# A change to a kernel

A Trainium2 kernel in raw Bass for eight cores. Each change is traced through the code before it is run; then its result is given, and at the end why.

## The inputs

From the reference program:

~~~python
kernel_name = 'mk_prb_d1_jaxref_1024_a4d800'
def setup_inputs(seed: int = 0):
    np.random.seed(seed)
    _w = jnp.asarray
    def _L0_attn_setup():
        import jax, jax.numpy as jnp
        import numpy as np
        B, S, H = (2, 8192, 1024)
        NUM_HEADS = 16
        HEAD_DIM = H // NUM_HEADS
        KERNEL = 7
        DILATION = 1
        SCALE = 1.0 / np.sqrt(HEAD_DIM)
        key = jax.random.key(seed)
        ks = jax.random.split(key, 9)
        init = 0.02
        return {'hidden_states': jax.random.normal(ks[0], (B, S, H), dtype=jnp.float32), 'w_q': jax.random.normal(ks[1], (H, H), dtype=jnp.float32) * init, 'b_q': jnp.zeros((H,), dtype=jnp.float32), 'w_k': jax.random.normal(ks[2], (H, H), dtype=jnp.float32) * init, 'b_k': jnp.zeros((H,), dtype=jnp.float32), 'w_v': jax.random.normal(ks[3], (H, H), dtype=jnp.float32) * init, 'b_v': jnp.zeros((H,), dtype=jnp.float32), 'w_o': jax.random.normal(ks[4], (H, H), dtype=jnp.float32) * init, 'b_o': jnp.zeros((H,), dtype=jnp.float32)}
    _L0_attn_in = _L0_attn_setup()
    def _L0_ffn_setup():
        import jax, jax.numpy as jnp
        import numpy as np
        EPS = 1e-05
        @jax.custom_vjp
        def ste_quantize(w):
            scale = jnp.maximum(jnp.mean(jnp.abs(w)), EPS)
            return jnp.clip(jnp.round(w / scale), -1.0, 1.0)
        def _ste_fwd(w):
            return (ste_quantize(w), None)
        def _ste_bwd(_, g):
            return (g,)
        ste_quantize.defvjp(_ste_fwd, _ste_bwd)
        key = jax.random.key(seed)
        k1, k2 = jax.random.split(key)
        x = jax.random.normal(k1, (8, 8192, 1024), dtype=jnp.float32)
        weight = jax.random.normal(k2, (1024, 1024), dtype=jnp.float32) * 0.02
        return {'x': x, 'weight': weight}
    _L0_ffn_in = _L0_ffn_setup()
    _d = {
        "L0_attn_hidden_states": _L0_attn_in["hidden_states"],
        "L0_attn_w_q": _L0_attn_in["w_q"],
        "L0_attn_b_q": _L0_attn_in["b_q"],
        "L0_attn_w_k": _L0_attn_in["w_k"],
        "L0_attn_b_k": _L0_attn_in["b_k"],
        "L0_attn_w_v": _L0_attn_in["w_v"],
        "L0_attn_b_v": _L0_attn_in["b_v"],
        "L0_attn_w_o": _L0_attn_in["w_o"],
        "L0_attn_b_o": _L0_attn_in["b_o"],
        "L0_ffn_weight": _L0_ffn_in["weight"],
    }
    _x0 = _d["L0_attn_hidden_states"]
    _d["L0_attn_hidden_states"] = jax.random.normal(jax.random.fold_in(jax.random.key(seed), 1), (2, 16384, 1024), dtype=_x0.dtype)
    del _x0
    return _d
~~~

## The kernel

This version passes the check below.

~~~python
import contextlib
import ml_dtypes
import numpy as np
import concourse.bass as bass
import concourse.mybir as mybir
from concourse.bass_utils import run_bass_kernel_spmd
F32 = mybir.dt.float32
BF16 = mybir.dt.bfloat16
AF = mybir.ActivationFunctionType
ALU = mybir.AluOpType
AX = mybir.AxisListType
H = 1024
NH = 16
NC = 8
OWN = 4096
TQ = 122
KW = 128
NW = 34
BW = 4
NB = (NW + BW - 1) // BW
BQ = BW * TQ
BK = BQ + KW - TQ
NL = 33
NO = OWN // KW
RT = 5
RC = RT * KW
AR = 2 * KW
ROWS = NL * KW
NEG = -1.0e30
def nwin(b):
    return min(BW, NW - BW * b)
def own_rows(i):
    return min(TQ, OWN - TQ * i)
def queries(b):
    return min(BQ, OWN - BQ * b)
def first_tile(b):
    return BQ * b // KW
def last_tile(b):
    return (TQ * (BW * b + nwin(b)) + KW - TQ - 1) // KW
def out_block(t):
    return min(b for b in range(NB) if first_tile(b) <= t and t + 1 <= last_tile(b))
def out_step(t):
    return (KW * t + KW - 1) // TQ
class Queues:
    def __init__(self):
        self.items = {e: [] for e in ("sync", "gpsimd", "tensor", "vector", "scalar")}
        self.count = {}
        self.point = {}
        self.seen = {e: {} for e in self.items}
    def do(self, eng, f, key=None):
        sem = None
        if key is not None:
            sem = eng
            self.count[sem] = self.count.get(sem, 0) + 1
            self.point[key] = (sem, self.count[sem])
        self.items[eng].append((f, sem, 1))
    def dma(self, eng, slot, f, key):
        self.count[slot] = self.count.get(slot, 0) + 16
        self.point[key] = (slot, self.count[slot])
        self.items[eng].append((f, slot, 16))
    def need(self, eng, *keys):
        for key in keys:
            sem, value = self.point[key]
            if self.seen[eng].get(sem, 0) < value:
                self.seen[eng][sem] = value
                self.items[eng].append((None, sem, value))
def build_program():
    nc = bass.Bass("TRN2", target_bir_lowering=False)
    x_h = nc.dram_tensor("x", [ROWS, H], F32, kind="ExternalInput").ap()
    w_h = {n: nc.dram_tensor(n, [H, H], F32, kind="ExternalInput").ap()
           for n in ("wq", "wk", "wv", "wo", "wft")}
    bias_h = nc.dram_tensor("bias", [128, 24], F32, kind="ExternalInput").ap()
    bo_h = nc.dram_tensor("bo", [128, H], F32, kind="ExternalInput").ap()
    id_h = nc.dram_tensor("idm", [128, 128], BF16, kind="ExternalInput").ap()
    mk_h = nc.dram_tensor("mk", [128, 3 * KW], F32, kind="ExternalInput").ap()
    out_h = nc.dram_tensor("out", [OWN, H], F32, kind="ExternalOutput").ap()
    q = Queues()
    NX, NR, NP = 3, 4, 3
    tile_of = {out_step(t): t for t in range(NO)}
    slots = (["cm", "cb", "ci", "bo"] + [f"{n}{k}{j}" for n in ("wq", "wk", "wv", "wo") for k in range(2) for j in range(2)] + [f"x{k}" for k in range(5)] + [f"r{k}" for k in range(NR)]
             + [f"o{k}" for k in range(NR)] + [f"t{k}{j}" for k in range(3) for j in range(RT)] + [f"te{k}" for k in range(2)]
             + [f"f{k}" for k in range(8)])
    with contextlib.ExitStack() as st:
        def sb(name, cols, dt):
            return st.enter_context(nc.sbuf_tensor(name, [128, cols], dt))
        def ps(name, cols=1024, dt=F32):
            return st.enter_context(nc.psum_tensor(name, [128, cols], dt))
        w_b = {n: sb(n + "_b", 8 * H, BF16) for n in ("wq", "wk", "wv", "wo", "wft")}
        xnt = [sb(f"xnt{k}", 8 * RC, BF16) for k in range(3)]
        qt = [sb(f"qt{k}", 8 * BQ + 8, BF16) for k in range(2)]
        kt = [sb(f"kt{k}", 8 * BK, BF16) for k in range(2)]
        v_sb = [sb(f"v{k}", H, BF16) for k in range(2)]
        x_sb = [sb(f"x{k}", H, F32) for k in range(NX)]
        xn = [sb(f"xn{k}", H, BF16) for k in range(2)]
        sm = [sb(f"sm{k}", 8 * KW, F32) for k in range(2)]
        en = [sb(f"en{k}", 8 * KW, BF16) for k in range(2)]
        et2 = sb("et", 2 * H, BF16)
        et = [et2[:, H * k:H * k + H] for k in range(2)]
        idm = sb("idm_sb", 128, BF16)
        att = sb("att", 8 * AR, BF16)
        xr = [sb(f"xr{k}", H, F32) for k in range(NR)]
        brow = sb("brow", H, F32)
        mk = sb("mk_sb", 3 * KW, F32)
        bias = sb("bias_sb", 24, F32)
        bq8 = sb("bq8", 8, F32)
        bvb = sb("bvb", 8 * 128, BF16)
        ones = sb("ones", 128, F32)
        cst = sb("cst", 4, F32)
        bst = [sb(f"bst{k}", 12, F32) for k in range(2)]
        mv = [sb(f"mv{k}", 4, F32) for k in range(2)]
        nmx = [sb(f"nmx{k}", 8, F32) for k in range(2)]
        den = [sb(f"den{k}", 8, F32) for k in range(2)]
        rec = [sb(f"rec{k}", 8, F32) for k in range(2)]
        wab = sb("wab", 16, F32)
        p_p, p_s, p_f = ps("p_p", 512 * NP), ps("p_s"), ps("p_f")
        p_a = ps("p_a", 512)
        p_t = [p_a[:, :].bitcast(BF16), p_f[:, 0:512].bitcast(BF16)]
        wf32 = ([xr[k][:, :] for k in range(NR)]
                + [xnt[2][:, 2 * H * k:2 * H * k + 2 * H].bitcast(F32) for k in range(2)]
                + [et2[:, :].bitcast(F32), att[:, :].bitcast(F32)])
        sems = {n: st.enter_context(nc.semaphore("s_" + n))
                for n in ["sync", "gpsimd", "tensor", "vector", "scalar"] + slots}
        block = st.enter_context(nc.Block())
        def rows_of(b, c, row, n):
            lo = c * RC + row - KW * first_tile(b)
            return xnt[b % 3][:, lo:lo + n]
        def weight_load(n, half, parts=(0, 1)):
            cols = slice(512 * half, 512 * half + 512)
            for k in parts:
                q.dma("gpsimd", f"{n}{half}{k}", lambda e, k=k: e.dma_start(
                    w_b[n][:, 4 * k * H:(4 * k + 4) * H].rearrange("p (c n) -> p c n", c=4, n=H)[:, :, cols],
                    w_h[n][512 * k:512 * k + 512, cols].rearrange("(c p) n -> p c n", c=4, p=128)),
                    ("w", n, half, k))
        def weight(n, half):
            return [("w", n, half, k) for k in range(2)]
        def constant_load():
            q.dma("sync", "cb", lambda e: e.dma_start(bias[:, :], bias_h[:, :]), "bias")
            q.dma("sync", "cm", lambda e: e.dma_start(mk[:, :], mk_h[:, :]), "mk")
        def consts():
            q.do("vector", lambda e: e.memset(ones[:, :], 1.0))
            q.do("vector", lambda e: e.memset(cst[:, 0:1], 1e-5))
            for k in range(2):
                q.do("vector", lambda e, k=k: e.memset(en[k][:, :], 0.0), "en0")
            for k in range(2):
                q.do("vector", lambda e, k=k: e.memset(qt[k][:, 8 * BQ:8 * BQ + 8], 0.0), "qt0")
            q.do("vector", lambda e: e.memset(cst[:, 1:2], -0.5), "cst")
        def bias_forms():
            q.need("vector", "bias")
            q.do("vector", lambda e: e.tensor_scalar_mul(bq8[:, :], bias[:, 0:8], 0.125), "bq8")
            q.do("vector", lambda e: e.tensor_copy(
                bvb[:, :].rearrange("p (c n) -> p c n", c=8, n=128),
                bias[:, 16:24][:, :, None].broadcast_to([128, 8, 128])), "bvb")
        def x_at(r):
            return {3: sm[0], 4: sm[1]}.get(r, x_sb[r % NX])
        def x_load(r):
            if r >= 5:
                q.need("sync", ("xn", {6: 0, 7: 1}.get(r, r - NX)))
            q.dma("sync", f"x{r % 5}", lambda e: e.dma_start(
                x_at(r)[:, :], x_h[KW * r:KW * r + KW, :]), ("x", r))
        def stats(r):
            xs, bs, m = x_at(r), bst[r % 2], mv[r % 2]
            q.need("vector", ("x", r), "cst")
            for k in range(2):
                q.do("vector", lambda e, k=k: e.bn_stats(
                    bs[:, 6 * k:6 * k + 6], xs[:, 512 * k:512 * k + 512]), ("bst", r, k))
            q.need("vector", ("bst", r, 1))
            if r >= 2:
                q.need("vector", ("xn", r - 2))
            q.do("vector", lambda e: e.bn_aggr(m[:, 0:2], bs[:, 0:12]), ("mv", r))
        def rstd(r):
            m = mv[r % 2]
            q.need("scalar", ("mv", r))
            q.do("scalar", lambda e: e.activation(
                m[:, 2:3], m[:, 1:2], AF.Ln, bias=cst[:, 0:1]), ("ln", r))
            q.need("scalar", ("ln", r))
            q.do("scalar", lambda e: e.activation(
                m[:, 3:4], m[:, 2:3], AF.Exp, scale=cst[:, 1:2]), ("rstd", r))
        def normalise(r):
            xs, m, xo = x_at(r), mv[r % 2], xn[r % 2]
            q.need("vector", ("rstd", r))
            if r >= 2:
                q.need("vector", *xn_read[r - 2])
            q.do("vector", lambda e: e.tensor_scalar(
                xo[:, :], xs[:, :], m[:, 0:1], m[:, 3:4], ALU.subtract, ALU.mult), ("xn", r))
        xn_read = {r: [] for r in range(NL)}
        def region_free(eng, b):
            if b == 2:
                q.need(eng, ("ternk", 4), ("ternk", 5))
            if b >= 3:
                t = max(t for t in range(NO) if out_block(t) == b - 3)
                q.need(eng, ("f", t), ("v", BW * (b - 3) + BW - 1), ("qk", b - 3))
        def region_at(b, r):
            lo = KW * (r - first_tile(b))
            return xnt[b % 3][:, :].rearrange("p (c n) -> p c n", c=8, n=RC)[:, :, lo:lo + KW]
        def xn_by_dma(b, r):
            q.need("sync", ("xn", r))
            region_free("sync", b)
            q.dma("sync", f"t{b % 3}{r - first_tile(b)}", lambda e: e.dma_start_transpose(region_at(b, r), xn[r % 2][:, :]),
                  ("xnt", b, r))
            xn_read[r].append(("xnt", b, r))
        t_last = {}
        def xn_by_pe(r, *blocks):
            q.need("tensor", ("xn", r), "idm")
            if r >= 2:
                q.need("tensor", t_last[r - 2])
            for c in range(8):
                q.do("tensor", lambda e, c=c: e.transpose(
                    p_t[r % 2][:, KW * c:KW * c + KW], xn[r % 2][:, 128 * c:128 * c + 128], idm[:, :]),
                    ("txn", r) if c == 7 else None)
            xn_read[r].append(("txn", r))
            for b in blocks:
                q.need("scalar", ("txn", r))
                q.do("scalar", lambda e, b=b: e.copy(
                    region_at(b, r), p_t[r % 2].rearrange("p (c n) -> p c n", c=8, n=KW)), ("xnt", b, r))
                t_last[r] = ("xnt", b, r)
        jobs = [0]
        def next_bank():
            n = jobs[0]
            jobs[0] += 1
            if n >= NP:
                q.need("tensor", ("pev", n - NP))
            return n, p_p[:, 512 * (n % NP):512 * (n % NP) + 512]
        def tiles_of(b):
            return range(first_tile(b), last_tile(b) + 1)
        def q_job(b, c):
            n, bank = next_bank()
            m = queries(b)
            q.need("tensor", *weight("wq", c // 4), *[("xnt", b, r) for r in tiles_of(b)])
            for k in range(8):
                q.do("tensor", lambda e, k=k: e.matmul(
                    bank[:, 0:m],
                    w_b["wq"][:, k * H + 128 * c:k * H + 128 * c + 128],
                    rows_of(b, k, BQ * b + 3, m),
                    start=(k == 0), stop=(k == 7)), ("pj", n) if k == 7 else None)
            q.need("scalar", ("pj", n), "bq8")
            if b >= 2:
                q.need("scalar", ("s", BW * (b - 2) + BW - 1, 1))
            q.do("scalar", lambda e: e.activation(
                qt[b % 2][:, c * BQ:c * BQ + m], bank[:, 0:m], AF.Identity,
                bias=bq8[:, c:c + 1], scale=0.125), ("pev", n))
            q.point[("q", b, c)] = q.point[("pev", n)]
        def k_job(b, c, by="vector"):
            n, bank = next_bank()
            m = queries(b) + KW - TQ
            q.need("tensor", *weight("wk", c // 4), *[("xnt", b, r) for r in tiles_of(b)])
            for k in range(8):
                q.do("tensor", lambda e, k=k: e.matmul(
                    bank[:, 0:m],
                    w_b["wk"][:, k * H + 128 * c:k * H + 128 * c + 128],
                    rows_of(b, k, BQ * b, m),
                    start=(k == 0), stop=(k == 7)), ("pj", n) if k == 7 else None)
            q.point[("qk", b)] = q.point[("pj", n)]
            q.need(by, ("pj", n), "bias")
            if b >= 2:
                q.need(by, ("s", BW * (b - 2) + BW - 1, 1))
            to = kt[b % 2][:, c * BK:c * BK + m]
            if by == "vector":
                q.do("vector", lambda e: e.tensor_scalar(
                    to, bank[:, 0:m], bias[:, 8 + c:9 + c], None, ALU.add), ("pev", n))
            else:
                q.do("scalar", lambda e: e.activation(
                    to, bank[:, 0:m], AF.Identity, bias=bias[:, 8 + c:9 + c]), ("pev", n))
            q.point[("k", b, c)] = q.point[("pev", n)]
        v_open = {}
        def v_job(i, jh):
            b, w = divmod(i, BW)
            n, bank = next_bank()
            q.need("tensor", *weight("wv", jh), *[("xnt", b, r) for r in tiles_of(b)])
            for k in range(8):
                q.do("tensor", lambda e, k=k: e.matmul(
                    bank, rows_of(b, k, TQ * i, KW),
                    w_b["wv"][:, k * H + 512 * jh:k * H + 512 * jh + 512],
                    start=(k == 0), stop=(k == 7)), ("pj", n) if k == 7 else None)
            if jh == 1:
                q.point[("v", i)] = q.point[("pj", n)]
            v_open[(i, jh)] = (n, bank)
        def v_evict(i, jh):
            n, bank = v_open.pop((i, jh))
            q.need("scalar", ("pj", n))
            if i >= 2:
                q.need("scalar", ("av", i - 2, 1))
            q.do("scalar", lambda e: e.copy(v_sb[i % 2][:, 512 * jh:512 * jh + 512], bank), ("pev", n))
            q.point[("vsb", i, jh)] = q.point[("pev", n)]
        def scores(i, hf):
            b, w = divmod(i, BW)
            q.need("tensor", "qt0")
            for c in range(4 * hf, 4 * hf + 4):
                q.need("tensor", ("q", b, min(c + 1, 7)), ("k", b, c))
            if i >= 1 or hf:
                q.need("tensor", ("sadd", i, 0) if hf else ("sadd", i - 1, 1))
            for c in range(4 * hf, 4 * hf + 4):
                for par in range(2):
                    col = 512 * par + KW * (c % 4)
                    rows = slice(64 * par, 64 * par + 64)
                    q.do("tensor", lambda e, c=c, col=col, rows=rows: e.matmul(
                        p_s[:, col:col + KW],
                        qt[b % 2][rows, c * BQ + w * TQ:c * BQ + w * TQ + KW],
                        kt[b % 2][rows, c * BK + w * TQ:c * BK + w * TQ + KW],
                        start=True, stop=True),
                        ("s", i, hf) if (c % 4 == 3 and par == 1) else None)
        def heads(t, n=TQ):
            return t[0:n, :].rearrange("p (h n) -> p h n", h=8, n=KW)
        def mask_max(i, hf):
            mt = 0 if i == 0 else (2 if i == NW - 1 else 1)
            q.need("vector", ("s", i, hf), "mk")
            if i >= 1:
                q.need("vector", ("en", i - 1, hf))
            q.do("vector", lambda e: e.tensor_tensor(
                heads(sm[hf]), heads(p_s),
                mk[0:TQ, KW * mt:KW * mt + KW][:, None, :].broadcast_to([TQ, 8, KW]),
                ALU.add), ("sadd", i, hf))
            q.need("vector", ("sadd", i, hf))
            if i >= 1:
                q.need("vector", ("exp", i - 1, hf))
            q.do("vector", lambda e: e.tensor_reduce(
                nmx[hf][0:TQ, :], heads(sm[hf]), AX.X, ALU.max, negate=True), ("nmx", i, hf))
        def exps(i, hf, of=range(8)):
            q.need("scalar", ("nmx", i, hf))
            if i >= 1:
                q.need("scalar", ("rec", i - 1, hf))
            for h in of:
                q.do("scalar", lambda e, h=h: e.activation(
                    sm[hf][0:TQ, KW * h:KW * h + KW], sm[hf][0:TQ, KW * h:KW * h + KW], AF.Exp,
                    bias=nmx[hf][0:TQ, h:h + 1], accum_out=den[hf][0:TQ, h:h + 1]),
                    ("exp", i, hf) if h == 7 else None)
        def weights(i, hf):
            q.need("vector", ("exp", i, hf))
            q.do("vector", lambda e: e.reciprocal(rec[hf][0:TQ, :], den[hf][0:TQ, :]), ("rec", i, hf))
            q.need("vector", ("rec", i, hf))
            if i >= 1:
                q.need("vector", ("et", i - 1, hf))
            else:
                q.need("vector", "en0")
            q.do("vector", lambda e: e.tensor_tensor(
                heads(en[hf]), heads(sm[hf]),
                rec[hf][0:TQ, :][:, :, None].broadcast_to([TQ, 8, KW]), ALU.mult), ("en", i, hf))
        def e_transpose(i, hf):
            q.need("sync", ("en", i, hf), ("av", i - 1, hf) if i >= 1 else ("ternk", 6))
            q.dma("sync", f"te{hf}", lambda e: e.dma_start_transpose(
                et[hf].rearrange("p (h n) -> p h n", h=8, n=KW), en[hf][:, :]), ("et", i, hf))
        def att_v(i, hf):
            q.need("tensor", ("et", i, hf), ("vsb", i, hf))
            if i >= 1 or hf:
                q.need("tensor", ("att", i, 0) if hf else ("att", i - 1, 1))
            for c in range(4):
                for par in range(2):
                    col, h = TQ * c, 4 * par + c
                    q.do("tensor", lambda e, c=4 * hf + c, par=par, col=col, h=h: e.matmul(
                        p_a[64 * par:64 * par + 64, col:col + TQ],
                        v_sb[i % 2][:, 128 * c + 64 * par:128 * c + 64 * par + 64],
                        et[hf][:, KW * h:KW * h + TQ],
                        start=True, stop=True), ("av", i, hf) if (c == 3 and par == 1) else None)
        def att_evict(i, hf):
            n = own_rows(i)
            q.need("scalar", ("av", i, hf))
            if i == 0:
                q.need("scalar", ("ternk", 7))
            if TQ * i + n > AR:
                q.need("scalar", ("o", (TQ * i + n - 1 - AR) // KW))
            done = 0
            while done < n:
                at = (TQ * i + done) % AR
                m = min(n - done, AR - at)
                q.do("scalar", lambda e, done=done, at=at, m=m: e.activation(
                    att[:, :].rearrange("p (c n) -> p c n", c=8, n=AR)[:, 4 * hf:4 * hf + 4, at:at + m],
                    p_a[:, 0:4 * TQ].rearrange("p (c n) -> p c n", c=4, n=TQ)[:, :, done:done + m],
                    AF.Copy, scale=wab[:, 13:14]), ("att", i, hf))
                done += m
        def p_out(t):
            return p_s if t == NO - 1 else p_f
        def f_proj(t):
            b = out_block(t)
            acc = p_out(t)
            q.need("tensor", "wft", *[("xnt", b, r) for r in (t, t + 1)])
            if t == NO - 1:
                q.need("tensor", ("sadd", NW - 1, 1))
            elif t >= 1:
                q.need("tensor", ("out", t - 1))
            for k in range(8):
                for jh in range(2):
                    q.do("tensor", lambda e, k=k, jh=jh: e.matmul(
                        acc[:, 512 * jh:512 * jh + 512], rows_of(b, k, KW * t + 3, KW),
                        w_b["wft"][:, k * H + 512 * jh:k * H + 512 * jh + 512],
                        start=(k == 0), stop=False), ("f", t) if (k == 7 and jh == 1) else None)
        def o_proj(t):
            i = out_step(t)
            acc = p_out(t)
            q.need("tensor", *weight("wo", 0), *weight("wo", 1), ("att", i, 0))
            order = [(k, jh) for k in range(8) for jh in range(2)]
            if t == NO - 1:
                order = [(k, jh) for kh in range(2) for jh in range(2) for k in range(4 * kh, 4 * kh + 4)]
            for k, jh in order:
                if (k, jh) == (4, 0):
                    q.need("tensor", ("att", i, 1))
                lo = k * AR + KW * t % AR
                q.do("tensor", lambda e, k=k, jh=jh, lo=lo: e.matmul(
                    acc[:, 512 * jh:512 * jh + 512], att[:, lo:lo + KW],
                    w_b["wo"][:, k * H + 512 * jh:k * H + 512 * jh + 512],
                    start=False, stop=(k == 7)), ("oh", t, jh) if k == 7 else None)
            q.point[("o", t)] = q.point[("oh", t, 1)]
        def xr_load(t):
            q.need("sync", ("st", t - NR) if t >= NR else ("ternk", t))
            q.dma("sync", f"r{t % NR}", lambda e: e.dma_start(
                xr[t % NR][:, :], x_h[3 + KW * t:3 + KW * t + KW, :]), ("xr", t))
        def xr_bias(t):
            q.need("gpsimd", ("xr", t), "brow")
            q.do("gpsimd", lambda e: e.tensor_tensor(
                xr[t % NR][:, :], xr[t % NR][:, :], brow[:, :], ALU.add), ("xrb", t))
        def out_add(t):
            q.need("vector", ("o", t), ("xrb", t))
            q.do("vector", lambda e: e.scalar_tensor_tensor(
                xr[t % NR][:, :], p_f[:, :], wab[:, 12:13], xr[t % NR][:, :], ALU.mult, ALU.add),
                ("out", t))
        def store(t):
            q.need("sync", ("out", t))
            q.dma("sync", f"o{t % NR}", lambda e: e.dma_start(
                out_h[KW * t:KW * t + KW, :], xr[t % NR][:, :]), ("st", t))
        def wf_load(k):
            q.dma("sync", f"f{k}", lambda e: e.dma_start(
                wf32[k], w_h["wft"][128 * k:128 * k + 128, :]), ("wf", k))
        def wf_abs(k, by):
            q.need(by, ("wf", k))
            if by == "vector":
                q.do("vector", lambda e: e.tensor_reduce(
                    wab[:, k:k + 1], wf32[k], AX.X, ALU.add, apply_absolute_value=True), ("wabs", k))
            else:
                q.do("scalar", lambda e: e.activation(
                    w_b["wft"][:, k * H:(k + 1) * H], wf32[k], AF.Abs, accum_out=wab[:, k:k + 1]),
                    ("wabs", k))
        def wf_sum():
            q.need("vector", *[("wabs", k) for k in range(8)])
            q.do("vector", lambda e: e.tensor_reduce(
                wab[:, 8:9], wab[:, 0:8], AX.X, ALU.add), "wsum")
        def wf_scale():
            q.need("tensor", "wsum", t_last[7])
            q.do("tensor", lambda e: e.matmul(
                p_f[:, 0:1], ones[:, :], wab[:, 8:9], start=True, stop=True), "wtot")
            q.need("vector", "wtot")
            q.do("vector", lambda e: e.tensor_scalar(
                wab[:, 9:10], p_f[:, 0:1], 1.0 / (H * H), 1e-5, ALU.mult, ALU.max), "wscale")
            q.need("vector", "wscale")
            q.do("vector", lambda e: e.tensor_scalar_mul(wab[:, 12:13], wab[:, 9:10], -1.0), "wneg")
            q.need("vector", "wneg")
            q.do("vector", lambda e: e.reciprocal(wab[:, 13:14], wab[:, 12:13]))
            q.do("vector", lambda e: e.tensor_scalar_mul(wab[:, 10:11], wab[:, 9:10], 0.5))
            q.do("vector", lambda e: e.tensor_scalar_mul(wab[:, 11:12], wab[:, 9:10], -0.5), "wthr")
        def wf_tern(j, k):
            up = w_b["wft"][:, k * H:(k + 1) * H]
            dn = brow[:, 512 * (j % 2):512 * (j % 2) + 512].bitcast(BF16)
            q.need("vector", "wthr")
            if j >= 2:
                q.need("vector", ("tern", j - 2))
            q.do("vector", lambda e: e.tensor_scalar(
                dn, wf32[k], wab[:, 10:11], None, ALU.is_gt), ("wup", k))
            q.need("vector", ("wup", k))
            q.do("vector", lambda e: e.scalar_tensor_tensor(
                up, wf32[k], wab[:, 11:12], dn, ALU.is_lt, ALU.subtract), ("tern", j))
            q.point["wft"] = q.point[("ternk", k)] = q.point[("tern", j)]
        def bias_half(jh):
            n, bank = next_bank()
            q.need("tensor", *weight("wo", jh), "bvb")
            for k in range(8):
                q.do("tensor", lambda e, k=k: e.matmul(
                    bank, bvb[:, 128 * k:128 * k + 128],
                    w_b["wo"][:, k * H + 512 * jh:k * H + 512 * jh + 512],
                    start=(k == 0), stop=(k == 7)), ("pj", n) if k == 7 else None)
            q.need("vector", ("pj", n), "bo")
            q.do("vector", lambda e: e.tensor_tensor(
                brow[:, 512 * jh:512 * jh + 512], bank, brow[:, 512 * jh:512 * jh + 512],
                ALU.add), ("pev", n))
            q.point["brow"] = q.point[("pev", n)]
        def bias_row():
            bias_half(0)
            bias_half(1)
        x_load(0)
        q.dma("sync", "ci", lambda e: e.dma_start(idm[:, :], id_h[:, :]), "idm")
        for r in (1, 2, 3):
            x_load(r)
        constant_load()
        q.need("gpsimd", ("x", 0))
        weight_load("wq", 0)
        weight_load("wq", 1)
        q.need("sync", ("w", "wq", 0, 1))
        x_load(4)
        consts()
        stats(0)
        rstd(0)
        for r in range(1, 4):
            stats(r)
            normalise(r - 1)
            rstd(r)
            xn_by_pe(r - 1, 0)
        bias_forms()
        normalise(3)
        xn_by_pe(3, 0, 1)
        for r in (5, 6, 7):
            x_load(r)
        q.need("gpsimd", ("x", 5))
        weight_load("wk", 0)
        q.need("sync", ("w", "wk", 0, 0))
        for k in range(8):
            wf_load(k)
        q.need("gpsimd", ("wf", 4))
        weight_load("wk", 1)
        weight_load("wv", 0)
        weight_load("wv", 1)
        weight_load("wo", 0)
        weight_load("wo", 1)
        for c in range(8):
            q_job(0, c)
            if 3 <= c <= 6:
                stats(c + 1)
                rstd(c + 1)
                if c >= 4:
                    normalise(c)
            if 5 <= c <= 6:
                xn_by_pe(c - 1, 1)
        normalise(7)
        for r in range(8, 8 + NX):
            x_load(r)
        xn_by_pe(6, 1)
        xn_by_pe(7, 1)
        for c in range(8):
            q_job(1, c)
        for k in range(8):
            wf_abs(k, "vector")
        wf_sum()
        for c in range(4):
            k_job(0, c, "scalar")
        wf_scale()
        terns = list(enumerate((6, 7, 4, 5, 0, 1, 2, 3)))
        def some_terns(lo, hi):
            for j, k in terns[lo:hi]:
                wf_tern(j, k)
        some_terns(0, 1)
        k_job(1, 0, "scalar")
        scores(0, 0)
        mask_max(0, 0)
        some_terns(1, 2)
        stats(8)
        some_terns(2, 4)
        k_job(1, 1, "scalar")
        for c in range(4, 8):
            exps(0, 0, range(2 * c - 8, 2 * c - 6))
            k_job(0, c, "scalar")
        rstd(8)
        weights(0, 0)
        k_job(1, 2, "scalar")
        scores(0, 1)
        mask_max(0, 1)
        some_terns(4, 6)
        for c in range(3, 6):
            k_job(1, c, "scalar")
            exps(0, 1, ((0, 1), (2, 3, 4), (5, 6, 7))[c - 3])
        weights(0, 1)
        v_job(0, 0)
        v_evict(0, 0)
        v_job(0, 1)
        v_evict(0, 1)
        k_job(1, 6, "scalar")
        e_transpose(0, 0)
        e_transpose(0, 1)
        def stats_of_step(s):
            b = 2 + s // BW
            r = first_tile(b) + 1 + s % BW if b < NB else NL
            return r if b < NB and r <= last_tile(b) else None
        def layer_norm_step(s):
            b, r = 2 + s // BW, stats_of_step(s)
            if r is not None:
                normalise(r)
                if s % BW == 0:
                    xn_by_dma(b, r - 1)
                xn_by_dma(b, r)
                if r + NX < NL:
                    x_load(r + NX)
        def output_step(s):
            before = tile_of.get(s - 1)
            if before is not None:
                out_add(before)
                store(before)
        for s in range(NW):
            b, w = divmod(s, BW)
            n = s + 1
            t = tile_of.get(s)
            after = stats_of_step(s + 1)
            qk = b >= 1 and b + 1 < NB
            if qk or n == NW:
                output_step(s)
                layer_norm_step(s)
            if qk:
                for c in (2 * w, 2 * w + 1):
                    q_job(b + 1, c)
                    k_job(b + 1, c)
            if n < NW:
                scores(n, 0)
                mask_max(n, 0)
                if s == 0:
                    some_terns(6, 7)
                if s == 1:
                    layer_norm_step(0)
                    stats(stats_of_step(1))
                    rstd(stats_of_step(1))
                v_job(n, 0)
                v_evict(n, 0)
                if qk:
                    exps(n, 0)
                v_job(n, 1)
                v_evict(n, 1)
                if s == 0:
                    k_job(1, 7, "scalar")
                if not qk:
                    output_step(s)
                scores(n, 1)
                mask_max(n, 1)
                if not qk and s >= 1:
                    layer_norm_step(s)
            if t is not None and t + 2 < NO and t >= 1:
                xr_load(t + 2)
            if t is not None and t >= 1:
                xr_bias(t)
            if after is not None and s >= 1:
                stats(after)
            if qk and n < NW:
                weights(n, 0)
            att_v(s, 0)
            att_evict(s, 0)
            if not qk and n < NW:
                exps(n, 0)
                weights(n, 0)
            if s == 0:
                some_terns(7, 8)
            if n < NW:
                e_transpose(n, 0)
            if t is not None:
                f_proj(t)
            if n < NW:
                exps(n, 1, range(4))
            att_v(s, 1)
            att_evict(s, 1)
            if n < NW:
                exps(n, 1, range(4, 8))
            if after is not None and s >= 1:
                rstd(after)
            if n < NW:
                weights(n, 1)
                e_transpose(n, 1)
            if s == 0:
                q.need("sync", "wft")
                q.dma("sync", "bo", lambda e: e.dma_start(brow[:, :], bo_h[:, :]), "bo")
                for k in range(3):
                    xr_load(k)
            if t == 0:
                bias_row()
                xr_bias(0)
            if t is not None:
                o_proj(t)
        t = NO - 1
        for jh in range(2):
            cols = slice(512 * jh, 512 * jh + 512)
            q.need("vector", ("oh", t, jh), ("xrb", t))
            q.do("vector", lambda e, cols=cols: e.scalar_tensor_tensor(
                xr[t % NR][:, cols], p_out(t)[:, cols], wab[:, 12:13], xr[t % NR][:, cols],
                ALU.mult, ALU.add), ("outh", jh))
            q.need("sync", ("outh", jh))
            q.dma("sync", f"o{t % NR}", lambda e, cols=cols: e.dma_start(
                out_h[KW * t:KW * t + KW, cols], xr[t % NR][:, cols]), ("st", t))
        for t in range(NO - NR, NO):
            q.need("sync", ("st", t))
        def run(e, items):
            for f, sem, n in items:
                if f is None:
                    e.wait_ge(sems[sem], n)
                elif sem is None:
                    f(e)
                else:
                    f(e).then_inc(sems[sem], n)
        @block.sync
        def _(e):
            run(e, q.items["sync"])
        @block.gpsimd
        def _(e):
            run(e, q.items["gpsimd"])
        @block.tensor
        def _(e):
            run(e, q.items["tensor"])
        @block.vector
        def _(e):
            run(e, q.items["vector"])
        @block.scalar
        def _(e):
            run(e, q.items["scalar"])
    return nc
def make_masks(core):
    t = np.arange(128)[:, None]
    j = np.arange(KW)[None, :]
    band = (j >= t) & (j <= t + 6)
    m = np.stack([band, band, band])
    half = NC // 2
    if core % half == 0:
        m[0][:, :3] = False
    if core % half == half - 1:
        m[2][:, OWN + 3 - TQ * (NW - 1):] = False
    add = np.where(m, np.float32(0.0), np.float32(NEG)).astype(np.float32)
    return np.ascontiguousarray(add.transpose(1, 0, 2).reshape(128, 3 * KW))
def kernel(L0_attn_hidden_states, L0_attn_w_q, L0_attn_b_q, L0_attn_w_k, L0_attn_b_k,
           L0_attn_w_v, L0_attn_b_v, L0_attn_w_o, L0_attn_b_o, L0_ffn_weight):
    x = np.ascontiguousarray(np.asarray(L0_attn_hidden_states, dtype=np.float32).reshape(-1, H))
    n_tok = x.shape[0]
    assert n_tok == NC * OWN
    xp = np.concatenate([np.zeros((3, H), np.float32), x,
                         np.zeros((ROWS - OWN - 3, H), np.float32)], axis=0)
    def vec(b):
        return np.asarray(b, np.float32).reshape(8, 128).T
    shared = {
        "wq": np.ascontiguousarray(L0_attn_w_q, dtype=np.float32),
        "wk": np.ascontiguousarray(L0_attn_w_k, dtype=np.float32),
        "wv": np.ascontiguousarray(L0_attn_w_v, dtype=np.float32),
        "wo": np.ascontiguousarray(L0_attn_w_o, dtype=np.float32),
        "wft": np.ascontiguousarray(np.asarray(L0_ffn_weight, np.float32).T),
        "bias": np.ascontiguousarray(np.concatenate(
            [vec(L0_attn_b_q), vec(L0_attn_b_k), vec(L0_attn_b_v)], axis=1)),
        "bo": np.ascontiguousarray(np.broadcast_to(
            np.asarray(L0_attn_b_o, np.float32).reshape(1, H), (128, H))),
    }
    nc = build_program()
    in_maps = []
    for c in range(NC):
        in_maps.append({**shared, "idm": np.eye(128).astype(ml_dtypes.bfloat16), "x": np.ascontiguousarray(xp[c * OWN:c * OWN + ROWS]),
                        "mk": make_masks(c)})
    res = run_bass_kernel_spmd(nc, in_maps, core_ids=list(range(NC)))
    out = np.concatenate([r["out"] for r in res.results], axis=0)
    return out.reshape(2, n_tok // 2, H).astype(np.float32)
~~~

## The check

Each version is built for the chip and then run in the instruction-level simulator with its race detector on. The run must end, and the outputs must be finite and agree with the reference within bounds. A version can fail by a data race, a semaphore race, a deadlock, NaN or inf, wrong values, a read of memory that it has not written, or a refusal by the build. The simulator fills memory that was never written with NaN and refuses most reads of bytes that still belong to an earlier tile.

## Change 1, to the kernel above

~~~diff
--- before.py
+++ after.py
@@ -27,6 +27,7 @@
 AR = 2 * KW
 ROWS = NL * KW
 NEG = -1.0e30
+LAST = ((0, 512), (512, 256), (768, 256))
 def nwin(b):
     return min(BW, NW - BW * b)
 def own_rows(i):
@@ -368,7 +369,7 @@
                 done += m
         def p_out(t):
             return p_s if t == NO - 1 else p_f
-        def f_proj(t):
+        def f_proj(t, ks=range(8)):
             b = out_block(t)
             acc = p_out(t)
             q.need("tensor", "wft", *[("xnt", b, r) for r in (t, t + 1)])
@@ -376,7 +377,7 @@
                 q.need("tensor", ("sadd", NW - 1, 1))
             elif t >= 1:
                 q.need("tensor", ("out", t - 1))
-            for k in range(8):
+            for k in ks:
                 for jh in range(2):
                     q.do("tensor", lambda e, k=k, jh=jh: e.matmul(
                         acc[:, 512 * jh:512 * jh + 512], rows_of(b, k, KW * t + 3, KW),
@@ -386,18 +387,20 @@
             i = out_step(t)
             acc = p_out(t)
             q.need("tensor", *weight("wo", 0), *weight("wo", 1), ("att", i, 0))
-            order = [(k, jh) for k in range(8) for jh in range(2)]
+            order = [(k, 512 * jh, 512) for k in range(8) for jh in range(2)]
             if t == NO - 1:
-                order = [(k, jh) for kh in range(2) for jh in range(2) for k in range(4 * kh, 4 * kh + 4)]
-            for k, jh in order:
-                if (k, jh) == (4, 0):
+                order = ([(k, 512 * jh, 512) for jh in range(2) for k in range(4)]
+                         + [(k, col, n) for col, n in LAST for k in range(4, 8)])
+            for k, col, n in order:
+                if k == 4 and col == 0:
                     q.need("tensor", ("att", i, 1))
                 lo = k * AR + KW * t % AR
-                q.do("tensor", lambda e, k=k, jh=jh, lo=lo: e.matmul(
-                    acc[:, 512 * jh:512 * jh + 512], att[:, lo:lo + KW],
-                    w_b["wo"][:, k * H + 512 * jh:k * H + 512 * jh + 512],
-                    start=False, stop=(k == 7)), ("oh", t, jh) if k == 7 else None)
-            q.point[("o", t)] = q.point[("oh", t, 1)]
+                q.do("tensor", lambda e, k=k, col=col, n=n, lo=lo: e.matmul(
+                    acc[:, col:col + n], att[:, lo:lo + KW],
+                    w_b["wo"][:, k * H + col:k * H + col + n],
+                    start=False, stop=(k == 7 and (col + n) % 512 == 0)),
+                    ("oc", t, col) if k == 7 else None)
+            q.point[("o", t)] = q.point[("oc", t, order[-1][1])]
         def xr_load(t):
             q.need("sync", ("st", t - NR) if t >= NR else ("ternk", t))
             q.dma("sync", f"r{t % NR}", lambda e: e.dma_start(
@@ -587,10 +590,13 @@
             if qk or n == NW:
                 output_step(s)
                 layer_norm_step(s)
-            if qk:
+            def projections():
                 for c in (2 * w, 2 * w + 1):
                     q_job(b + 1, c)
                     k_job(b + 1, c)
+            late = qk and t is None and w < BW - 1
+            if qk and not late:
+                projections()
             if n < NW:
                 scores(n, 0)
                 mask_max(n, 0)
@@ -622,6 +628,8 @@
                 stats(after)
             if qk and n < NW:
                 weights(n, 0)
+            if t == NO - 1:
+                f_proj(t, range(4))
             att_v(s, 0)
             att_evict(s, 0)
             if not qk and n < NW:
@@ -631,8 +639,10 @@
                 some_terns(7, 8)
             if n < NW:
                 e_transpose(n, 0)
+            if late:
+                projections()
             if t is not None:
-                f_proj(t)
+                f_proj(t, range(4, 8) if t == NO - 1 else range(8))
             if n < NW:
                 exps(n, 1, range(4))
             att_v(s, 1)
@@ -655,13 +665,13 @@
             if t is not None:
                 o_proj(t)
         t = NO - 1
-        for jh in range(2):
-            cols = slice(512 * jh, 512 * jh + 512)
-            q.need("vector", ("oh", t, jh), ("xrb", t))
+        for col, n in LAST:
+            cols = slice(col, col + n)
+            q.need("vector", ("oc", t, col), ("xrb", t))
             q.do("vector", lambda e, cols=cols: e.scalar_tensor_tensor(
                 xr[t % NR][:, cols], p_out(t)[:, cols], wab[:, 12:13], xr[t % NR][:, cols],
-                ALU.mult, ALU.add), ("outh", jh))
-            q.need("sync", ("outh", jh))
+                ALU.mult, ALU.add), ("outc", col))
+            q.need("sync", ("outc", col))
             q.dma("sync", f"o{t % NR}", lambda e, cols=cols: e.dma_start(
                 out_h[KW * t:KW * t + KW, cols], xr[t % NR][:, cols]), ("st", t))
         for t in range(NO - NR, NO):
~~~

### Trace

1. Hunks in order.
- `LAST`: three column pieces, (0,512), (512,256), (768,256).
- `f_proj(t, ks)`: the k loop runs over `ks`; waits, `start=(k == 0)` and key `("f", t)` are unchanged.
- `o_proj`: the order becomes (k, col, n). For t = 31 the k = 4..7 matmuls are split by `LAST`; `stop` and the keys `("oc", t, col)` change. Touches `p_f`, `p_s`, semaphore `tensor`.
- Main loop: the q/k jobs become `projections()`, with `late = qk and t is None and w < BW - 1`. Touches `p_p` banks, `qt`, `kt`.
- `f_proj(31, range(4))` is issued before `att_v(s, 0)`.
- `projections()` runs after `e_transpose(n, 0)` when late; `f_proj(31, range(4, 8))` stays at the old place.
- Tail: three VectorE reads of `p_s`, three stores on slot `o3`, keys `("outc", col)`.

2. Which steps are late? `out_step(t) = (128t+127)//122` gives 1 for t=0, 20 for t=19 (2559//122), 22 for t=20 (2687//122), and 33 for t=31 (4095//122). The steps without a tile are s=0 and s=21. At s=0, b=0 and `qk` is false. At s=21, b=5, w=1 and `qk` is true, so s=21 is the only late step: jobs c=2,3 for block 6.

3. Does the late `projections()` break PSUM bank reuse? `next_bank` waits on `("pev", n - NP)` with NP=3.
- New job order at s=21: V0, V1, Q2, K2, Q3, K3. Each `v_evict` follows its `v_job` at once, and each q/k job records its own eviction, so every key exists when needed.
- Each eviction is queued directly after its own matmuls and waits only on earlier-recorded points. The single recorded order is therefore a valid schedule, and no wait cycle forms.
- The closure is called in the same trip, so b=5, w=1 still hold.

4. Does it break `qt[0]`/`kt[0]`?
- Earlier readers are the scores of block 4. The eviction keeps `("s", BW * (b - 2) + BW - 1, 1)`, here ("s",19,1).
- `scores(22, ·)` at s=21 belongs to block 5 and reads `qt[1]`/`kt[1]`.
- The first reader of block 6 is `scores(24, 0)` at s=23, which needs `("q", 6, min(c+1,7))` and `("k", 6, c)`; c=2,3 are recorded at s=21.
- The `xnt` reads keep `("xnt", b, r)`. `("qk", 6)` is last set by `k_job(6, 7)` at s=23, so `region_free` sees the same point. The move is ordered on both sides.

5. Split `f_proj(31)` at s=33 (b=8, w=1, n=34=NW).
- `out_block(31)`: first_tile(7)=3416//128=26 and last_tile(7)=(3904+5)//128=30, too small. first_tile(8)=30 and last_tile(8)=(4148+5)//128=32, so b=8.
- `("xnt",8,31)` and `("xnt",8,32)` come from layer-norm steps 24 and 25, so both exist.
- `p_s` is overwritten only after `("sadd", NW - 1, 1)`, recorded at s=32 by `mask_max(33, 1)`. It is the last VectorE read of `p_s`, and its count covers `("sadd",33,0)`.
- Between the halves, `att_v(33,0)` writes `p_a` with `start=True`. The Trainium skill, "PSUM — Partial Sum Buffer", says a first matmul clears the written bits of its own bank only. `p_a` is a separate tensor of one bank, so k=4..7 still accumulate in `p_s`.
- `("f",31)` is set in the second call and never waited on. This split is sound.

6. `o_proj` for t<31: n=512, so `(col+n) % 512 == 0` and `stop` is as before. `order[-1]` is (7,512,512), and `("o", t)` is the last matmul. Behaviour is the same as before.

7. `o_proj(31)` arithmetic. Columns 0:512, 512:768 and 768:1024 each receive k=0..3 from the first list and k=4..7 from the second, all with `start=False` onto bits set by `f_proj`. The wait on `("att", 33, 1)` fires at (4,0,512), before any k≥4 matmul. Each output lies inside one bank. The sums are complete.

8. Banks. `p_s` has 1024 fp32 columns, which is two 2 KiB banks, and `p_p` (3) + `p_s` (2) + `p_f` (2) + `p_a` (1) fills all eight. Columns 512:768 are bytes 2048..3071 and columns 768:1024 are bytes 3072..4095. Both pieces lie in the second bank of `p_s`, on all 128 partitions.

9. Tail order on TensorE, with T the count at `("oc",31,0)`:
- k=4..7 into 0:512, increment to T.
- k=4..7 into 512:768, increment to T+1, key `("oc",31,512)`.
- k=4..7 into 768:1024, increment to T+2. These four matmuls carry no wait.

VectorE, piece by piece:
- Piece 0 waits for T and reads the first bank while TensorE writes the second. The banks differ.
- Piece 1 runs `q.need("vector", ("oc", t, col), ("xrb", t))` with col=512, so it waits for T+1, then reads `p_out(t)[:, 512:768]`.
- Piece 2 waits for T+2, after all matmuls.

Is the piece 1 read ordered against the matmuls into 768:1024? VectorE waits for T+1 only, which precedes them. TensorE's last wait in `o_proj` is `("att",33,1)` on the scalar semaphore; none refers to `("outc",512)`. The same skill page states that two engines on one bank and quadrant at once collide even at disjoint columns, raising `PSUM_COLLISION`, and that PSUM must be guarded by bank and quadrant, not by address. So a VectorE read and four TensorE writes of one bank have no order between them. In the earlier version the split fell at column 512, a bank boundary. Actual overlap in time depends on how long piece 0 holds VectorE, but the missing order does not depend on the schedule.

10. Accumulation group. At k=7, col=512, `(512+256) % 512 = 256`, so `stop` is false; the group in that bank is closed only by (7,768,256). Piece 1 may thus read while the group is open. The PSUM page allows a synchronised read of a partial sum and says the last flag has no visible effect, and columns 512:768 are complete at T+1. This adds no separate value fault; how the simulator treats an open group is not among the printed lines.

11. Tail stores. `xr[3]` pieces and `out_h` pieces are disjoint by column, and each store waits on its `("outc", col)`.
- Slot `o3` carried t=3,7,…,27: 7×16=112. The three stores bring it to 160, and `("st",31)` is overwritten to 160, the full total.
- The final loop waits on t=28..31 only, on o0..o3, so no intermediate value of `o3` is awaited there.
- The wait for 112 in `xr_load(31)` precedes these stores on the sync queue. No ambiguous wait arises.

12. Weighing. Steps 3–7 and 11 close on quoted waits. The one open fault is in step 9: the VectorE read of `p_s[:, 512:768]` is unordered with the matmuls into `p_s[:, 768:1024]` in the same bank. A refusal over the open group in step 10 is a lesser possibility. The forecast is a data race in the form of a PSUM bank conflict at the second tail piece.

Verdict before the run: it fails with a data race (chance of passing: 14 in 100).

### Result

The version failed with a data race.

~~~text
PsumBankConflict: PSUM bank conflict (core 0): DVE READ(p_s) and the earlier PE WRITE(p_s) both use PSUM bank 4, partitions 0-31, and nothing orders them: the earlier instruction is PE instruction #3893 and engine DVE is only synchronized with PE instructions through #3889.
Prior Instruction I-4863 :  PE Matmult out=[dt.float32@p_s_set+768:[[1024, 128], [1, 256]]] in=[dt.bfloat16@wo_b_set+7936:[[8192, 128], [1, 256]], dt.bfloat16@att_set+1920:[[2048, 128], [1, 128]]] start_tensor_calc=False stop_tensor_calc=True tile_size=(128, 128) tile_position=(0, 0)  update:S[s_tensor]++1
Current Instruction I-6023 : DVE TensorScalarPtr out=[dt.float32@xr3_set+512:[[1024, 128], [1, 256]]] in=[dt.float32@p_s_set+512:[[1024, 128], [1, 256]], dt.float32@wab_set+12:[[16, 128], [1, 1]], dt.float32@xr3_set+512:[[1024, 128], [1, 256]]] op0=AluOpType.mult reverse0=False op1=AluOpType.add reverse1=False apply_transpose=False is_tensor_scalar_addr=False is_scalar_tensor_tensor=True is_tensor_tensor_scan=False negate_second_output=False  update:S[s_vector]++1
~~~

## Trying a fix

Step 9 found it: DVE's `TensorScalarPtr` reads `p_s` columns 512:768, synchronized through PE #3889 (k = 7, col 512), while #3893 (k = 7, col 768) writes bank 4. The 512 piece must wait for `("oc", t, 768)`; three adds and stores remain.

~~~diff
--- before.py
+++ after.py
@@ -668,5 +668,5 @@
         for col, n in LAST:
             cols = slice(col, col + n)
-            q.need("vector", ("oc", t, col), ("xrb", t))
+            q.need("vector", ("oc", t, 768 if col else 0), ("xrb", t))
             q.do("vector", lambda e, cols=cols: e.scalar_tensor_tensor(
                 xr[t % NR][:, cols], p_out(t)[:, cols], wab[:, 12:13], xr[t % NR][:, cols],
~~~

The first piece still waits for its own bank alone. The second waits until all four matmuls into columns 768:1024 are done, so no write remains against its read, and the third needs no further wait. The key exists before the tail and TensorE never waits for the tail, so no cycle arises. The bank's group is now closed by the `stop` at column 768; per-column group tracking is the remaining risk, a small one. Chance of passing: 90 in 100.

The patched version passed the check.

The pass confirms that ordering the 512 read behind the write at 768 clears the conflict and that the check finds no other fault in the patched version, which was not run on a chip. It cures the fault with only the order that the shared bank needs. The second add can no longer overlap the last four matmuls, though its store can still overlap the third add. Columns 768:1024 in a bank of `p_f`, free after `("out", 30)`, might keep that overlap, but this is untested.

## Why change 1 failed

The rule is on the Trainium skill page "PSUM — Partial Sum Buffer": two engines must not use one bank and quadrant without an order between them, even at disjoint columns.

The original kernel split at column 512, a bank boundary, and its second read waited for the last matmul.

A chip would be harmed whenever the read and those matmuls overlap in time: the page reports `PSUM_COLLISION` and mostly wrong data for the colliding reader (not run on a chip).

The trace in hindsight. Steps 8 and 9 decided it, and they hold. One aside in step 4 is wrong, though harmless: `region_free` runs only for blocks up to 8 and waits on `("qk", b - 3)`, so it never waits on `("qk", 6)`, and `xnt[0]` is not rewritten after block 6. Step 10 left the simulator's treatment of an open accumulation group to unprinted lines. The failing run shows that the build accepted the kernel and that the bank conflict was reported first. The patched version does not settle the question either: its second read waits until the matmul with `stop` true at column 768 has closed the group. It keeps the late `projections()` and the split `f_proj` in `p_s` behind `("sadd", NW - 1, 1)`, and it passed, in line with steps 3 to 5.

To carry over. When a PSUM result is evacuated in column pieces while matmuls still write later pieces, map each piece to its 2 KiB bank (512 fp32 columns). A read must be ordered against every matmul into its bank and quadrant, not only those into its own columns.
